# A change to a kernel

A Trainium2 kernel in raw Bass. Each change is traced through the code before it is run; then its result is given, and at the end why.

## The inputs

From the reference program:

~~~python
kernel_name = 'mk_xattn_ffn_d1_seqx_r8_371e19'
~~~

The reference program's inputs, by name, type and shape:

~~~text
x: float32 [32, 64, 128]
ctx_1024: float32 [32, 64, 128]
L0_xattn_Wq: float32 [128, 128]
L0_xattn_bq: float32 [128]
L0_xattn_Wk: float32 [128, 128]
L0_xattn_bk: float32 [128]
L0_xattn_Wv: float32 [128, 128]
L0_xattn_bv: float32 [128]
L0_ffn_gate_w: float32 [128, 8]
L0_ffn_gate_b: float32 [8]
L0_ffn_w1: float32 [8, 128, 1024]
L0_ffn_b1: float32 [8, 1024]
L0_ffn_w2: float32 [8, 512, 128]
L0_ffn_b2: float32 [8, 128]
~~~

## The kernel

This version passes the check below. Parts that the changes do not touch are left out, as marked.

~~~python
from contextlib import ExitStack
import numpy as np
import concourse.bass as bass
from concourse import mybir
F32 = mybir.dt.float32
F32R = mybir.dt.float32r
BF16 = mybir.dt.bfloat16
I32 = mybir.dt.int32
ALU = mybir.AluOpType
ACT = mybir.ActivationFunctionType
AX = mybir.AxisListType.X
P = 128
BATCH, SEQ, D = 32, 64, 128
TOK = BATCH * SEQ
NT = TOK // P
G = NT // 2
SLOTS = SEQ // 2
E = 8
FF = 512
FC = FF // P
CH = 2
XT = 256
MAX_TILES = (CH * TOK - E) // XT + E
HALVES = XT // P
AHEAD = 3
NCOL = HALVES * (MAX_TILES + AHEAD)
HOT_STARTS = (0, NT // 4, NT // 2, NT - NT // 4, NT - NT // 8)
HOT_PARTS = tuple(zip(HOT_STARTS, HOT_STARTS[1:] + (NT,)))
QUAD = D // 4
TURNS = (range(0, 4), range(4, 8), range(8, 12), range(12, 14), range(14, NT))
NEG = -3.0e38
LN_EPS = 1e-5
BACK = ((0, 3), (3, 8), (8, 13), (13, NT))
LOGISTIC_R, LOGISTIC_N = 3.9, 10
_W = [("ident", 128), ("fwd", 2 * 128), ("alt", 2 * 2), ("wave", 1), ("dc", 3 * 128),
      ("inv", 2 * 3 * 128), ("tri", 128), ("ones", 128), ("iota", 128), ("pcol", CH),
      ("rev", E), ("steps", E), ("reset", E * NT), ("dummy", NCOL)]
COL, _at = {}, 0
for _name, _n in _W:
    COL[_name] = (_at, _at + _n)
    _at += _n
NCONST = _at
NFIRST = COL["inv"][0]
FROM_RE = {(0, 0, 0): (0, 1), (0, 0, 1): (2, 1), (1, 0, 0): (2, -1), (1, 0, 1): (0, 1),
           (0, 1, 0): (1, 1), (0, 1, 1): (3, 1), (1, 1, 0): (3, 1), (1, 1, 1): (1, -1)}
FROM_IM = {(0, 0, 0): (1, -1), (0, 0, 1): (3, -1), (1, 0, 0): (3, -1), (1, 0, 1): (1, 1),
           (0, 1, 0): (0, 1), (0, 1, 1): (2, 1), (1, 1, 0): (2, -1), (1, 1, 1): (0, 1)}
def constants():
# ... lines 49 to 51 left out
    mem_scale = 0.4 * dop + 0.3 * ser + 0.3 * nor
    c = np.zeros((P, NCONST), np.float64)
    def put(name, v):
        c[:, COL[name][0]:COL[name][1]] = np.asarray(v, np.float64).reshape(P, -1)
# ... lines 56 to 58 left out
    for b in range(2):
        fwd[b * SEQ:(b + 1) * SEQ, 0, b] = np.cos(ang)
        fwd[b * SEQ:(b + 1) * SEQ, 1, b] = -np.sin(ang)
    put("fwd", np.stack([fwd, fwd * mem_scale], 1))
    alt = np.zeros((P, 2))
    for b in range(2):
        alt[b * SEQ:(b + 1) * SEQ, b] = (-1.0) ** s
    put("alt", np.concatenate([alt, alt * mem_scale], 1))
    freq = np.arange(SEQ, dtype=np.float64)
    cubed = np.exp(3j * 1.5 * np.arctan(np.log(freq + 1e-10)))
    weight = np.array([cubed[0]] + [cubed[j] + np.conj(cubed[SEQ - j]) for j in range(1, SLOTS)])
    turn = weight[:, None] * np.exp(2j * np.pi * np.outer(k, s) / SEQ) / SEQ / 2
    inv = np.zeros((P, 2, 3, P))
    for b in range(4):
        rows, tile, cols = slice(b * SLOTS, (b + 1) * SLOTS), b // 2, slice((b % 2) * SEQ, (b % 2 + 1) * SEQ)
        inv[rows, tile, 0, cols] = turn.real
        inv[rows, tile, 1, cols] = -turn.imag
        inv[rows, tile, 2, cols] = turn.imag
    put("inv", inv)
    lam = np.arange(SEQ) / SEQ
    alpha = float(np.clip(1.0 * (1.0 + 0.5 * (1.5 - 2.0) / 2.0), 0.1, 3.0))
    beta = 2 * 1 + 1 - 2 * 1.5
    wave = np.sin(alpha * lam) * np.cos(-2.0 * lam + beta * lam ** 2)
    put("wave", np.tile(1.0 + 0.1 * wave, 2))
    put("ident", np.eye(P))
    put("tri", np.triu(np.ones((P, P)), 1))
    put("ones", np.ones((P, P)))
    put("iota", np.tile(np.arange(P), (P, 1)))
    put("pcol", np.arange(P)[:, None] + P * np.arange(CH)[None, :])
    put("rev", np.tile(E - np.arange(E), (P, 1)))
    put("steps", np.tile(XT * np.arange(E), (P, 1)))
    reset = np.ones((P, E, NT))
    reset[:, :, 0] = 0
    put("reset", reset)
    put("dummy", CH + CH * TOK + P * np.arange(NCOL)[None, :] + np.arange(P)[:, None])
    dc = np.zeros((P, 3, P))
    for part in range(3):
        for i in range(3):
            dc[3 * part + i, i] = SEQ * (np.arange(P) % SLOTS == 0)
    put("dc", dc)
    nyq = np.zeros((BATCH, NT, P))
    for b in range(BATCH):
        nyq[b, b // 2, (b % 2) * SEQ:(b % 2 + 1) * SEQ] = (-1.0) ** s * cubed[SLOTS].real / SEQ
    return c.astype(np.float32), nyq.reshape(BATCH, -1).astype(np.float32), float(mem_scale)
class Steps:
    def __init__(self, eng, sem):
        self.eng, self.sem, self.n, self.base = eng, sem, 0, 0
    def done(self, ins):
        ins.then_inc(self.sem, 1)
        self.n += 1
    def settle(self):
        self.eng.wait_ge(self.sem, self.base + self.n)
    def enter(self, at, per_body):
        self.start, self.per_body = self.n, per_body
        self.base, self.n = self.start + at * per_body, 0
    def leave(self, times):
        assert self.n == self.per_body, (self.n, self.per_body)
        self.base, self.n = 0, self.start + times * self.per_body
def build(nc, x, ctx_in, wq, bq, wk, bk, wv, bv, gate_w, gate_b, w1, b1, w2, b2, cst, nyq, out, mem_scale):
    xn_dram = nc.dram_tensor("xn_rows", [TOK, D], F32, kind="Internal").ap()
    y_rows = CH * TOK + P * NCOL
    y_dram = nc.dram_tensor("y_rows", [y_rows, D], F32, kind="Internal").ap()
    tiles = lambda ap: ap.rearrange("(t p) d -> p t d", p=P)
    x_t, ctx_t, out_t, xn_t = tiles(x), tiles(ctx_in), tiles(out), tiles(xn_dram)
    with ExitStack() as ctx:
        def sb(name, shape, dt=F32):
            return ctx.enter_context(nc.sbuf_tensor(name, shape, dt))
        def sem(name):
            return ctx.enter_context(nc.semaphore(name))
        const = sb("const", [P, NCONST])
        shared_a = sb("shared_a", [P, NT * P])
        nyq_inv = shared_a
        xq = sb("xq", [P, CH, NT, D])
        x_sb, q_sb = xq[:, 0], xq[:, 1]
        ctx_sb = sb("ctx_sb", [P, NT, D])
        x1_sb = sb("x1_sb", [P, NT, D])
        w_raw = sb("w_raw", [P, 3, D])
        basis = sb("basis", [P, 3, 2, 2 * D])
        bias_col = sb("bias_col", [P, 3])
        bias_part = sb("bias_part", [P, 9], BF16)
        bias_rest = sb("bias_rest", [P, 3])
        ident_b = sb("ident_b", [P, P], BF16)
        warm = sb("warm", [P, 2 * D], BF16)
        shared_b = sb("shared_b", [P, CH * NT * NCOL])
        bbasis = sb("bbasis", [P, 2 * D], BF16)
        dc9 = sb("dc9", [P, 3, P], BF16)
# ... lines 145 to 160 left out
        prod1 = sb("prod1", [P, 4, 256])
        half1 = sb("half1", [P, 4, 128])
        prod2 = sb("prod2", [P, 4, 256])
        half2 = sb("half2", [P, 4, 128])
        mat = sb("mat", [P, 2, 2, 64])
        mat2 = sb("mat2", [P, 2, 2, 64])
        sums = sb("sums", [P, 2, 14 * QUAD])
        q_n = sb("q_n", [BATCH, 128])
        prod_n = sb("prod_n", [BATCH, 2, 256])
        half_n = sb("half_n", [BATCH, 2, 128])
        mat_n = sb("mat_n", [BATCH, 2, 64])
        sums_n = sb("sums_n", [P, 2, 64])
        logit = sb("logit", [P, NT, E])
        logit2 = sb("logit2", [P, NT, E])
        rt = sums[:].rearrange("p a b -> p (a b)")[:, 0:6 * NT * E].rearrange("p (n t e) -> p n t e", n=6, e=E)
        hot = sb("hot", [P, CH, NT, E])
        chosen = sb("chosen", [P, E, NT])
        ranks = sb("ranks", [P, E, NT])
        slot_e = sb("slot_e", [P, E, NT])
        ex = sb("ex", [P, 10, E])
        ex2 = sb("ex2", [P, E, E])
# ... lines 182 to 200 left out
        xT_lo = sb("xT_lo", [P, XT], F32R)
        act, silu = prod1, prod2
        x_now = sb("x_now", [P, HALVES, D])
        y_in = xq[:].rearrange("p j t d -> p (j t) d").rearrange("p (t j) d -> p t j d", j=CH)
        x1T = res = ctx_sb
        x1T_bank = lambda t: t // 4 if t < NT - 2 else 0
        bank = ctx.enter_context(nc.psum_tensor("bank", [P, 8, 512], F32))
        def C(name, rows=P):
            return const[0:rows, COL[name][0]:COL[name][1]]
        def sums_from(m2, s):
            n0 = m2[:, 0].rearrange("p q (c d) -> p q c d", d=QUAD)
            n1 = m2[:, 1].rearrange("p q (c d) -> p q c d", d=QUAD)
            add = s.rearrange("p (q r d) -> p q r d", q=2, d=QUAD)[:, :, 0:5:4]
            sub = s[:, 3 * QUAD:9 * QUAD].rearrange("p (q r d) -> p q r d", q=2, d=QUAD)[:, :, 0:3:2]
            return (add, n0[:, :, ::-1], n1), (sub, n0[:, ::-1, ::-1], n1[:, ::-1])
        const_in, rest_in, ctx_in_s, w_in, small_in = (sem(n) for n in ("const_in", "rest_in", "ctx_in", "w_in", "small_in"))
        x_in = [sem(f"x_in{c}") for c in range(2)]
        bias_in, b1_in, w1_hi_ready, w1_ready = (sem(n) for n in ("bias_in", "b1_in", "w1_hi_ready", "w1_ready"))
        w1_in = [sem(f"w1_in{i}") for i in range(4)]
        ident_ready, bias_split, warm_ready, w1_first_hi = (sem(n) for n in ("ident_ready", "bias_split", "warm_ready", "w1_first_hi"))
        w2_in, nyq_in, padded = sem("w2_in"), sem("nyq_in"), sem("padded")
        w_turned, basis_ready, parts_ready, bias_ready, b1_turned, b1_ready = (
            sem(n) for n in ("w_turned", "basis_ready", "parts_ready", "bias_ready", "b1_turned", "b1_ready"))
        v_step, p_step, a_step = sem("v_step"), sem("p_step"), sem("a_step")
        var_ready, sd_ready, norm_ready, exp_ready, scale_ready = (
            sem(n) for n in ("var_ready", "sd_ready", "norm_ready", "exp_ready", "scale_ready"))
        q_ready, nyq_dft, nyq_spec, nyq_proj, nyq_q, nyq_sums = (
            sem(n) for n in ("q_ready", "nyq_dft", "nyq_spec", "nyq_proj", "nyq_q", "nyq_sums"))
        q_basis_ready, last_sums = sem("q_basis_ready"), sem("last_sums")
        dft_done, spec_ready, qk_done, v_done, prod1_ready, half1_ready, prod2_ready, half2_ready, sums_ready, att_done, x1_ready = (
            sem(n) for n in ("dft_done", "spec_ready", "qk_done", "v_done", "prod1_ready", "half1_ready", "prod2_ready",
                             "half2_ready", "sums_ready", "att_done", "x1_ready"))
        var2_ready, sd2_ready, scale2_ready, xn_ready, xn_out, x1_turned, x1T_ready, gate_done = (
            sem(n) for n in ("var2_ready", "sd2_ready", "scale2_ready", "xn_ready", "xn_out", "x1_turned",
# ... lines 235 to 240 left out
        x_moved, xT_turned, xT_hi_ready, xT_ready, up_done, silu_ready, act_ready, down_done, y_ready = (
            sem(n) for n in ("x_moved", "xT_turned", "xT_hi_ready", "xT_ready", "up_done", "silu_ready", "act_ready", "down_done", "y_ready"))
        lists_taken = sem("lists_taken")
        y_in_s = [sem(f"y_in{c}") for c in range(4)]
        p_ready, second_ready, res_ready, out_done = (sem(n) for n in ("p_ready", "second_ready", "res_ready", "out_done"))
        block = ctx.enter_context(nc.Block())
        @block.sync
        def _(sp):
            for c in range(2):
                sp.dma_start(x_sb[:, 8 * c:8 * c + 8, :], x_t[:, 8 * c:8 * c + 8, :]).then_inc(x_in[c], 16)
            sp.dma_start(ctx_sb[:], ctx_t).then_inc(ctx_in_s, 16)
            sp.wait_ge(x_in[1], 16)
            sp.dma_start(w1_pair[0], w1[0:2].rearrange("e d h -> d e h")).then_inc(w1_in[0], 16)
            sp.dma_start(const[:, NFIRST:], cst[:, NFIRST:]).then_inc(rest_in, 16)
            sp.wait_ge(padded, 3)
            sp.dma_start(nyq_inv[0:BATCH, :], nyq).then_inc(nyq_in, 16)
            def load_w1(i):
                sp.dma_start(w1_pair[i], w1[2 * i:2 * i + 2].rearrange("e d h -> d e h")).then_inc(w1_in[i], 16)
            load_w1(1)
            sp.dma_start(b2_sb[:].rearrange("p e d -> p (e d)"),
                         b2.rearrange("e d -> (e d)").partition_broadcast(P)).then_inc(small_in, 16)
            sp.dma_start(w2_sb[:], w2.rearrange("e (c f) d -> f (e c) d", f=P)).then_inc(w2_in, 16)
            sp.wait_ge(x1_ready, G)
            load_w1(2)
            for c in range(4):
                sp.wait_ge(xn_ready, 4 * (c + 1))
                sp.dma_start(xn_t[:, 4 * c:4 * c + 4, :], q_sb[:, 4 * c:4 * c + 4, :]).then_inc(xn_out, 16)
            sp.wait_ge(xn_out, 64)
            load_w1(3)
            sp.wait_ge(bounds_ready, 1)
            last = sp.value_load(bounds[0:1, E - 1:E], min_val=E, max_val=MAX_TILES)
            for h in range(HALVES):
                sp.wait_ge(scattered[0][h], ((last + 1) // 2) * 16 + 16)
                sp.wait_ge(scattered[1][h], (last // 2) * 16 + 32)
            sp.wait_ge(w1_ready, E)
            y_back = y_dram[0:CH * TOK].rearrange("(p t j) d -> p t j d", t=NT, j=CH)
            for c, (first, end) in enumerate(BACK):
                sp.dma_start(y_in[:, first:end], y_back[:, first:end]).then_inc(y_in_s[c], 16)
            for c, (first, end) in enumerate(BACK):
                sp.wait_ge(res_ready, c + 1)
                sp.dma_start(out_t[:, first:end, :], res[:, first:end, :]).then_inc(out_done, 16)
            sp.wait_ge(out_done, 64)
        @block.scalar
        def _(a):
# ... lines 285 to 293 left out
            nc.scalar.activation(tok[:, 3, :], tok[:, 2, :], ACT.Sqrt).then_inc(sd_ready, 1)
            nc.scalar.activation(tok[:, 6, :], tok[:, 1, :], ACT.Sqrt, scale=float(D)).then_inc(sd_ready, 1)
            nc.scalar.activation(taken_a[:], tok[0:1, 2, 0:1], ACT.Exp)
            a.wait_ge(norm_ready, 1)
# ... lines 298 to 300 left out
            def to_basis(m, table):
                for (r, ri, c), (part, sign) in table.items():
                    at = r * 128 + ri * 64 + c * QUAD
                    nc.scalar.activation(basis[:, :, m, at:at + QUAD], turned[:, :, part * QUAD:(part + 1) * QUAD],
                                         ACT.Copy, scale=float(sign)).then_inc(basis_ready, 1)
            to_basis(0, FROM_RE)
            to_basis(1, FROM_IM)
            def high_part(e):
                if e % 2 == 0:
                    a.wait_ge(w1_in[e // 2], 16)
                nc.scalar.activation(w1_hi[:, e, :], w1_pair[e // 2][:, e % 2, :], ACT.Copy).then_inc(w1_hi_ready, 1)
            a.wait_ge(scale_ready, 1)
            def normalise(tiles):
                for t in tiles:
                    nc.scalar.activation(q_sb[:, t, :], x_sb[:, t, :], ACT.Identity,
                                         bias=tok[:, 10, t:t + 1], scale=tok[:, 9, t:t + 1]).then_inc(q_ready, 1)
            def keep_spectra(g, par):
                a.wait_ge(dft_done, g + 1)
                nc.scalar.activation(spec[:, par].rearrange("p s r n -> p (s r n)"), bank[:, par, :],
                                     ACT.Copy).then_inc(spec_ready, 1)
            def keep_q(g, par):
                a.wait_ge(qk_done, g + 1)
                nc.scalar.activation(q_basis[:, par, :], bank[:, 2 + par, 0:256], ACT.Copy).then_inc(q_basis_ready, 1)
# ... lines 324 to 332 left out
            a.wait_ge(nyq_dft, 1)
            nc.scalar.activation(spec_n[:], bank[:, 7, 0:2 * BATCH], ACT.Copy).then_inc(nyq_spec, 1)
            a.wait_ge(nyq_proj, 1)
            nc.scalar.activation(q_n[:], bank[0:BATCH, 6, 0:128], ACT.Copy).then_inc(nyq_q, 1)
            for e in range(2, 4):
                high_part(e)
# ... lines 339 to 345 left out
            def keep_x1T(n, tiles):
                a.wait_ge(x1_turned, n)
                k = len(tiles)
                nc.scalar.activation(x1T[:, tiles[0]:tiles[0] + k, :].rearrange("p t n -> p (t n)"),
                                     bank[:, x1T_bank(tiles[0]), 0:k * P], ACT.Copy).then_inc(x1T_ready, 1)
# ... lines 351 to 360 left out
            for j in range(CH):
                n = slice(j * NT, (j + 1) * NT)
                a.wait_ge(hot_hi_ready, j + 1)
                nc.scalar.activation(hot_val[:, n, 0, :], hot_hi[:, n], ACT.Copy, scale=C("pcol")[:, j:j + 1]).then_inc(hot_p_ready, 1)
            for t in range(NT):
                nc.scalar.activation(by_choice(hot_val)[:, :, t, 1, :], hot_hi.rearrange("p (j t) c -> p j t c", j=CH)[:, :, t, :],
                                     ACT.Copy, scale=float(t + 1)).then_inc(hot_c_ready, 1)
            for e in range(4, E):
                high_part(e)
            nc.scalar.activation(taken_a[:], C("pcol", 1)[:, 0:1], ACT.Silu)
            def keep_xT_hi(n):
                a.wait_ge(xT_turned, n + 1)
                nc.scalar.activation(xT_hi[:], bank[:, 4, 0:XT], ACT.Copy).then_inc(xT_hi_ready, 1)
# ... lines 374 to 391 left out
        def _(v):
            st = Steps(v, v_step)
            def op(fn, *args, **kw):
                if st.n:
                    st.settle()
                st.done(fn(*args, **kw))
            tt, ts, stt, cp = nc.vector.tensor_tensor, nc.vector.tensor_scalar, nc.vector.scalar_tensor_tensor, nc.vector.tensor_copy
            def ln_moments(part):
                me, mo, ve, vo = (stats[:, part, j] for j in (1, 4, 2, 5))
                st.done(tt(tok[:, 0, part], me, mo, ALU.add))
                st.done(tt(tok[:, 1, part], me, mo, ALU.subtract))
                st.done(tt(tok[:, 2, part], ve, vo, ALU.add))
                st.settle()
                st.done(ts(tok[:, 0, part], tok[:, 0, part], 0.5, None, ALU.mult))
                st.done(tt(tok[:, 1, part], tok[:, 1, part], tok[:, 1, part], ALU.mult))
                op(stt, tok[:, 1, part], tok[:, 1, part], D / 4.0, tok[:, 2, part], ALU.mult, ALU.add)
                st.settle()
                st.done(ts(tok[:, 2, part], tok[:, 1, part], 1.0 / D, LN_EPS, ALU.mult, ALU.add))
                return ts(tok[:, 1, part], tok[:, 1, part], 1.0 / D, None, ALU.mult)
            def ln_rstd(part):
                st.done(nc.vector.reciprocal(tok[:, 4, part], tok[:, 3, part]))
                op(tt, tok[:, 5, part], tok[:, 4, part], tok[:, 4, part], ALU.mult)
                op(tt, tok[:, 5, part], tok[:, 5, part], tok[:, 2, part], ALU.mult)
                op(ts, tok[:, 5, part], tok[:, 5, part], -0.5, 1.5, ALU.mult, ALU.add)
                op(tt, tok[:, 4, part], tok[:, 4, part], tok[:, 5, part], ALU.mult)
            every = slice(0, NT)
            nc.vector.memset(warm[:], 0.0).then_inc(warm_ready, 1)
            for pad in (bbasis[:], nyq_inv[:], sums_n[:].rearrange("p q n -> p (q n)")):
                nc.vector.memset(pad, 0.0).then_inc(padded, 1)
            v.wait_ge(padded, 3)
            for c in range(2):
                v.wait_ge(x_in[c], 16)
                for t in range(8 * c, 8 * c + 8):
                    st.done(nc.vector.bn_stats(stats[:, t, :], x_sb[:, t, :]))
            st.settle()
            ln_moments(every).then_inc(var_ready, 1)
            v.wait_ge(const_in, 16)
            cp(ident_b[:], C("ident")).then_inc(ident_ready, 1)
            cp(dc9[:].rearrange("p i n -> p (i n)"), C("dc")).then_inc(bias_ready, 1)
            v.wait_ge(var_ready, 1)
            v.wait_ge(sd_ready, 2)
# ... lines 433 to 444 left out
            st.settle()
            stt(tok[:, 10, :], tok[:, 9, :], -1.0, tok[:, 0, :], ALU.mult, ALU.mult).then_inc(scale_ready, 1)
            v.wait_ge(parts_ready, 1)
            parts = bank[0:9, 5, 128:256]
# ... lines 449 to 452 left out
            def low_part(e):
                if e < 2:
                    v.wait_ge(w1_first_hi, e + 1)
                else:
                    v.wait_ge(w1_hi_ready, e - 1)
                tt(w1_lo[:, e, :], w1_pair[e // 2][:, e % 2, :], w1_hi[:, e, :].bitcast(F32), ALU.subtract).then_inc(w1_ready, 1)
            v.wait_ge(w1_in[0], 16)
            for e in range(2):
                cp(w1_hi[:, e, :], w1_pair[0][:, e, :]).then_inc(w1_first_hi, 1)
            for e in range(2):
                low_part(e)
            v.wait_ge(b1_turned, 1)
            cp(b1_col[:], bank[:, 3, 0:E * 2 * FC]).then_inc(b1_ready, 1)
            def multiply(left, right, prod, rows=P):
                n = prod.shape[1]
                for j in range(2):
                    l = left[:, :, j * QUAD:(j + 1) * QUAD].unsqueeze(2).to_broadcast([rows, n, 4, QUAD])
                    r = right[:, 128 * j:128 * j + 128].rearrange("p (m c) -> p m c", c=QUAD).unsqueeze(
                        1).to_broadcast([rows, n, 4, QUAD])
                    o = prod[:, :, 128 * j:128 * j + 128].rearrange("p n (m c) -> p n m c", c=QUAD)
                    last = tt(o, l, r, ALU.mult)
                return last
            def combine(half, dst):
                h = half[:].rearrange("p (i q) n -> p i q n", i=2)
                st.done(tt(dst[:, :, 0, :], h[:, :, 0, 0:64], h[:, :, 1, 64:128], ALU.subtract))
                st.done(tt(dst[:, :, 1, :], h[:, :, 0, 64:128], h[:, :, 1, 0:64], ALU.add))
            def residual(g, par):
                v.wait_ge(att_done, g + 1)
                pair = bass.ds(2 * g, 2)
                tt(x1_sb[:, pair, :], x_sb[:, pair, :], bank[:, 6 + par, 0:256].rearrange("p (t d) -> p t d", t=2),
                   ALU.add).then_inc(x1_ready, 1)
            def residual_stats(g):
                v.wait_ge(x1_ready, g + 1)
                for j in range(2):
                    st.done(nc.vector.bn_stats(stats[:, bass.ds(2 * g + j, 1), :], x1_sb[:, bass.ds(2 * g + j, 1), :]))
            def add_halves(prod, half):
                st.done(tt(half[:], prod[:, :, 0:128], prod[:, :, 128:256], ALU.add))
            def stage(g, par, residuals, beside=None):
                qk = bank[:, 2 + par, :].rearrange("p (s n) -> p s n", s=2)
                left = q_basis[:, par, :].rearrange("p (n d) -> p n d", n=4)
                v.wait_ge(q_basis_ready, g + 1)
                multiply(left, qk[:, 1, :], prod1).then_inc(prod1_ready, 1)
                for r, p in residuals:
                    residual(r, p)
                v.wait_ge(prod1_ready, g + 1)
                add_halves(prod1, half1)
                for r, p in residuals:
                    residual_stats(r)
                if beside:
                    beside()
                st.settle()
                combine(half1, mat)
                st.settle()
                if g:
                    v.wait_ge(half2_ready, g)
                v.wait_ge(v_done, g + 1)
                multiply(mat[:].rearrange("p i q d -> p (i q) d"), bank[:, 4 + par, 0:256], prod2).then_inc(prod2_ready, 1)
            stage(0, 0, [])
            stage(1, 1, [])
            def combine_n(dst):
                st.done(tt(half_n[:], prod_n[:, :, 0:128], prod_n[:, :, 128:256], ALU.add))
                st.settle()
                tt(dst[:, 0, :], half_n[:, 0, 0:64], half_n[:, 1, 64:128], ALU.subtract).then_inc(nyq_sums, 1)
                tt(dst[:, 1, :], half_n[:, 0, 64:128], half_n[:, 1, 0:64], ALU.add).then_inc(nyq_sums, 1)
            v.wait_ge(nyq_q, 1)
            st.done(multiply(q_n[:].rearrange("p (n d) -> p n d", n=2), bank[0:BATCH, 6, 256:512], prod_n, BATCH))
            st.settle()
            combine_n(mat_n)
            def nyquist_v():
                v.wait_ge(nyq_sums, 2)
                st.done(multiply(mat_n, bank[0:BATCH, 7, 128:384], prod_n, BATCH))
            stage(2, 0, [], beside=nyquist_v)
            st.settle()
            combine_n(sums_n[0:BATCH])
            stage(3, 1, [(0, 0), (1, 1)])
            v.wait_ge(rest_in, 16)
            st.done(cp(tri_b[:], C("tri")))
            st.done(cp(ones_b[:], C("ones")))
            st.done(cp(iota_b[:], C("iota")))
            for g in range(4, G):
                stage(g, g % 2, [(g - 2, g % 2)])
            v.wait_ge(prod2_ready, G)
            add_halves(prod2, half1)
            st.settle()
            combine(half1, mat)
            st.settle()
            (o, n0, n1), (o2, m0, m1) = sums_from(mat, sums[:, 1])
            tt(o, n0, n1, ALU.add).then_inc(last_sums, 1)
            tt(o2, m0, m1, ALU.subtract).then_inc(last_sums, 1)
            residual(G - 2, 0)
            residual_stats(G - 2)
            residual(G - 1, 1)
            residual_stats(G - 1)
            st.settle()
            ln_moments(every).then_inc(var2_ready, 1)
            by_tile_e = lambda ap: ap.rearrange("p (t e) -> p t e", e=E)
            over_e = lambda ap: ap.unsqueeze(2).to_broadcast([P, NT, E])
            over_t = lambda ap: ap.unsqueeze(1).to_broadcast([P, NT, E])
            rev = over_t(C("rev"))
            v.wait_ge(gate_done, NT + 1)
# ... lines 553 to 557 left out
            st.settle()
            stt(tok[:, 10, :], tok[:, 4, :], -1.0, tok[:, 0, :], ALU.mult, ALU.mult).then_inc(scale2_ready, 1)
            op(tt, logit2[:], logit2[:], over_e(tok[:, 4, :]), ALU.mult)
            v.wait_ge(small_in, 48)
            op(tt, logit[:], logit2[:], gb_sb[:].to_broadcast([P, NT, E]), ALU.add)
            def choose(src, best, onehot):
                op(nc.vector.tensor_reduce, best, src, AX, ALU.max)
                op(tt, rt[:, 0], src, over_e(best), ALU.is_equal)
                op(tt, rt[:, 1], rt[:, 0], rev, ALU.mult)
                op(nc.vector.tensor_reduce, tok[:, 14, :], rt[:, 1], AX, ALU.max)
                op(tt, onehot, rev, over_e(tok[:, 14, :]), ALU.is_equal)
# ... lines 569 to 573 left out
            st.done(tt(chosen[:], by_e(hot[:, 0]), by_e(hot[:, 1]), ALU.add))
            tt(tok[:, 12, :], tok[:, 15, :], tok[:, 11, :], ALU.subtract).then_inc(gap_ready, 1)
            op(nc.vector.tensor_tensor_scan, ranks[:].rearrange("p e t -> p (e t)"), C("reset"),
               chosen[:].rearrange("p e t -> p (e t)"), 0.0, ALU.mult, ALU.add)
            st.settle()
            cp(rowsum[:], ranks[:, :, NT - 1]).then_inc(rowsum_ready, 1)
            v.wait_ge(counted, 1)
            op(cp, ex[:, 0, :], bank[:, 3, E:2 * E])
# ... lines 582 to 585 left out
            op(nc.vector.tensor_tensor_scan, ex[:, 2, :], C("ones")[:, 0:E], ex[:, 1, :], 0.0, ALU.mult, ALU.add)
            op(tt, ex[:, 3, :], ex[:, 2, :], ex[:, 1, :], ALU.subtract)
            cp(bounds[:], ex[:, 2, :]).then_inc(bounds_ready, 1)
            op(stt, ex[:, 4, :], ex[:, 3, :], float(XT), bank[:, 3, 0:E], ALU.mult, ALU.add)
            op(tt, slot_e[:], ranks[:], chosen[:], ALU.subtract)
# ... lines 591 to 622 left out
            st.settle()
            ts(lists_all[:, 0:MAX_TILES + AHEAD, 0, :], by_tile(row[:, 4, :]), 0.0, None, ALU.max).then_inc(rows_ready, 1)
            op(ts, row[:, 5, :], row[:, 5, :], float(NT), -1.0, ALU.mult, ALU.add)
            op(tt, row[:, 5, :], row[:, 5, :], bank[:, 7, NCOL:2 * NCOL], ALU.add)
            op(stt, row[:, 2, :], row[:, 3, :], (CH * NT - 1.0 / P) / CH, row[:, 5, :], ALU.mult, ALU.add)
            st.settle()
            stt(lists_all[:, AHEAD:, 1, :], by_tile(row[:, 2, :]), float(CH), by_tile(row[:, 1, :]), ALU.mult, ALU.add).then_inc(rows_ready, 1)
            def keep_xT(n):
                v.wait_ge(xT_hi_ready, n + 1)
                tt(xT_lo[:], bank[:, 4, 0:XT], xT_hi[:].bitcast(F32), ALU.subtract).then_inc(xT_ready, 1)
            def move_x(n):
                cp(x_now[:], xg[:, bass.ds(n % 2, 1)].rearrange("p o h d -> p (o h) d")).then_inc(x_moved, 1)
            def end_of(e):
                return v.value_load(bounds[0:1, e:e + 1], min_val=e + 1, max_val=MAX_TILES)
# ... lines 637 to 685 left out
        def _(p):
# ... lines 687 to 690 left out
            def chain(fn, *args):
                if st.n:
                    st.settle()
                st.done(fn(*args))
            chain(copy, bias_part[:, 0:3], bias_col[:])
            chain(tt, bias_rest[:], bias_col[:], bias_part[:, 0:3], ALU.subtract)
            chain(copy, bias_part[:, 3:6], bias_rest[:])
            st.settle()
            tt(bias_part[:, 6:9], bias_rest[:], bias_part[:, 3:6], ALU.subtract).then_inc(bias_split, 1)
            def finish(g, par):
                h = half2[:].rearrange("p (i q) n -> p i q n", i=2)
                p.wait_ge(prod2_ready, g + 1)
                tt(half2[:], prod2[:, :, 0:128], prod2[:, :, 128:256], ALU.add).then_inc(half2_ready, 1)
                p.wait_ge(half2_ready, g + 1)
                st.done(tt(mat2[:, :, 0, :], h[:, :, 0, 0:64], h[:, :, 1, 64:128], ALU.subtract))
                st.done(tt(mat2[:, :, 1, :], h[:, :, 0, 64:128], h[:, :, 1, 0:64], ALU.add))
                st.settle()
                if g >= 2:
                    p.wait_ge(att_done, g - 1)
                (o, n0, n1), (o2, m0, m1) = sums_from(mat2, sums[:, par])
                st.done(tt(o, n0, n1, ALU.add))
                tt(o2, m0, m1, ALU.subtract).then_inc(sums_ready, 1)
                st.settle()
            for g in range(G - 1):
                finish(g, g % 2)
            for n, (par, h) in enumerate((par, h) for par, h in ((0, 0), (0, 1), (1, 0), (1, 1), (1, 0), (1, 1))):
                at = CH * TOK + P * HALVES * MAX_TILES + 32 * n
                p.dma_start(y_dram[at:at + 32], const[0:32, 0:D]).then_inc(scattered[par][h], 16)
            p.wait_ge(bounds_ready, 1)
            last = p.value_load(bounds[0:1, E - 1:E], min_val=E, max_val=MAX_TILES)
            p.wait_ge(rows_ready, 1)
            def take_waits(cell):
                tt(taken[:, cell:cell + 1], C("pcol", 1)[:, 0:1], C("pcol", 1)[:, 0:1], ALU.add)
            def gather(par, offsets):
                for h in range(HALVES):
                    nc.gpsimd.indirect_dma_start(
                        out=xg[:, par, h, :], out_offset=None, in_=xn_dram,
                        in_offset=bass.IndirectOffsetOnAxis(ap=offsets[:, h:h + 1], axis=0)).then_inc(gathered[par][h], 16)
            def take_lists(t, par, pair):
                p.wait_ge(x_moved, t + 2)
                for h in range(HALVES):
                    p.wait_ge(scattered[par][h], 16 * pair + 16 * (1 + par))
                nc.gpsimd.tensor_copy(lists_now[:, par], lists_all[:, bass.ds(t + AHEAD, 1)].rearrange(
                    "p o k h -> p (o k) h")).then_inc(lists_taken, 1)
                p.wait_ge(lists_taken, t + 1)
            def scatter(t, par):
                p.wait_ge(y_ready, t + 2)
                take_waits(1)
                for h in range(HALVES):
                    nc.gpsimd.indirect_dma_start(
                        out=y_dram, out_offset=bass.IndirectOffsetOnAxis(ap=lists_now[:, par, 1, h:h + 1], axis=0),
                        in_=y_sb[:, par, h, :], in_offset=None).then_inc(scattered[par][h], 16)
            p.wait_ge(xn_out, 64)
            gather(0, lists_all[:, 0, 0])
# ... lines 745 to 759 left out
        def _(pe):
# ... lines 761 to 765 left out
            def keep_warm(times):
                for _ in range(times):
                    mm(bank[:, 0, 0:256], warm[:, 0:P], warm[:], start=True, stop=True)
# ... lines 769 to 775 left out
            def nyquist(s, src, tiles):
                for t in tiles:
                    if s == 0:
                        pe.wait_ge(q_ready, t + 1)
                    last = mm(bank[:, 7, s * BATCH + 2 * t:s * BATCH + 2 * t + 2], src[:, t, :],
                              C("alt")[:, 2 * s:2 * s + 2], start=True, stop=True, skip_group_check=True)
                return last
# ... lines 783 to 788 left out
            pe.wait_ge(ident_ready, 1)
            mm(bank[0:9, 5, 128:256], bias_part[:], ident_b[:], start=True, stop=True, skip_group_check=True).then_inc(parts_ready, 1)
            pe.wait_ge(b1_in, 16)
            tr(bank[:, 3, 0:E * 2 * FC], b1_rows[:], ident[0:E * 2 * FC, 0:E * 2 * FC]).then_inc(b1_turned, 1)
            def dft(g):
                if g >= 2:
                    pe.wait_ge(spec_ready, g - 1)
                y = bank[:, g % 2, :].rearrange("p (s r n) -> p s r n", s=2, r=2)
                for s, src in ((1, ctx_sb), (0, q_sb)):
                    if s == 0:
                        pe.wait_ge(q_ready, 2 * g + 2)
                    for j in range(2):
                        last = mm(y[:, s, :, 64 * j:64 * j + 64], src[:, 2 * g + j, :],
                                  C("fwd")[:, 128 * s:128 * s + 128].rearrange("p (r n) -> p r n", r=2), start=True, stop=True)
                last.then_inc(dft_done, 1)
            def project(g):
# ... lines 805 to 807 left out
                for i in range(3):
# ... lines 809 to 812 left out
                    src = spec[:, par, min(i, 1)]
                    mm(dst, src[:, 0], basis[:, i, 0, :], start=False, stop=False, skip_group_check=True)
                    last = mm(dst, src[:, 1], basis[:, i, 1, :], start=False, stop=True, skip_group_check=True)
                    if i == 1:
                        last.then_inc(qk_done, 1)
                last.then_inc(v_done, 1)
            def inverse(g):
                if g < G - 1:
                    pe.wait_ge(sums_ready, g + 1)
                else:
                    pe.wait_ge(last_sums, 2)
                if g >= 2:
                    pe.wait_ge(x1_ready, g - 1)
                s = sums[:, g % 2, :].rearrange("p (n d) -> p n d", d=QUAD)
                inv = C("inv").rearrange("p (j m n) -> p j m n", j=2, m=3)
                for j in range(2):
                    at = bank[:, 6 + g % 2, 128 * j:128 * j + 128]
                    o = at.rearrange("p (q d) -> p q d", q=4)
                    mm(at, inv[:, j, 0], sums[:, g % 2, 4 * QUAD:8 * QUAD], start=True, stop=False, skip_group_check=True)
                    mm(o[:, 0:3:2], inv[:, j, 1], s[:, 3:12:8][:, ::-1], start=False, stop=False, skip_group_check=True)
                    mm(o[:, 1:4:2], inv[:, j, 2], s[:, 0:9:8][:, ::-1], start=False, stop=False, skip_group_check=True)
                    last = mm(o, nyq_inv[:, (2 * g + j) * P:(2 * g + j + 1) * P],
                              sums_n[:].rearrange("p q (c d) -> p c q d", d=QUAD), start=False, stop=True, skip_group_check=True)
                last.then_inc(att_done, 1)
            def turn_x1(groups):
                for tiles in groups:
                    for t in tiles:
                        pe.wait_ge(x1_ready, t // 2 + 1)
                        at = (t - tiles[0]) * P
                        last = tr(bank[:, x1T_bank(t), at:at + P], x1_sb[:, t, :], ident)
                    last.then_inc(x1_turned, 1)
            def gate_sum():
                pe.wait_ge(prod2_ready, G - 1)
                pe.wait_ge(small_in, 48)
                mm(bank[:, 4, NT * E:(NT + 1) * E], C("ones"), gw_sb[:], start=True, stop=True).then_inc(gate_done, 1)
            def gate(groups):
                for tiles in groups:
                    pe.wait_ge(x1T_ready, TURNS.index(tiles) + 1)
                    for t in tiles:
                        mm(bank[:, 4, t * E:(t + 1) * E], x1T[:, t, :], gw_sb[:], start=True, stop=True).then_inc(gate_done, 1)
            dft(0)
            nyquist(1, ctx_sb, range(NT - 4, NT))
# ... lines 855 to 866 left out
            for i in range(3):
                dst = bank[0:BATCH, 6, 256 * i:256 * i + 256] if i < 2 else bank[0:BATCH, 7, 128:384]
                n = 256 if i else 128
                last = mm(dst[:, 0:n], spec_n[:, min(i, 1), :], basis[:, i, 0, 0:n], start=True, stop=True)
            last.then_inc(nyq_proj, 1)
            pe.wait_ge(rest_in, 16)
            pe.wait_ge(nyq_in, 16)
            for g in range(1, G):
                if g + 1 < G:
                    project(g + 1)
                if g + 2 < G:
                    dft(g + 2)
                if g == 2:
                    pe.wait_ge(nyq_sums, 4)
                    inverse(0)
                if g == G - 1:
                    pe.wait_ge(prod1_ready, G - 1)
                    keep_warm(2)
                    turn_x1(TURNS[0:3])
                    gate_sum()
                    gate(TURNS[0:2])
                if g >= 2:
                    inverse(g - 1)
# ... lines 890 to 896 left out
            mm(bank[:, 3, 0:E], tri_b[:], rowsum[:], start=True, stop=True)
            mm(bank[:, 3, E:2 * E], ones_b[:], rowsum[:], start=True, stop=True).then_inc(counted, 1)
            pe.wait_ge(bounds_ready, 1)
            ends = [pe.value_load(bounds[0:1, e:e + 1], min_val=e + 1, max_val=MAX_TILES) for e in range(E)]
            pe.wait_ge(hot_p_ready, CH)
            for t in range(NT):
                if t in HOT_STARTS:
# ... lines 904 to 910 left out
            def turn_x():
                for h in range(HALVES):
                    last = tr(bank[:, 4, h * P:(h + 1) * P], x_now[:, h, :], ident)
                last.then_inc(xT_turned, 1)
            def heat(times):
                for _ in range(times):
                    mm(bank[:, 0, 0:256], ident, C("fwd"), start=True, stop=True)
# ... lines 918 to 920 left out
            heat(2)
            pe.wait_ge(w2_in, 16)
            for e in range(E):
                pe.wait_ge(w1_ready, e + 1)
# ... lines 925 to 946 left out
_INS = ["x", "ctx_1024", "L0_xattn_Wq", "L0_xattn_bq", "L0_xattn_Wk", "L0_xattn_bk", "L0_xattn_Wv", "L0_xattn_bv",
        "L0_ffn_gate_w", "L0_ffn_gate_b", "L0_ffn_w1", "L0_ffn_b1", "L0_ffn_w2", "L0_ffn_b2"]
def kernel(**inputs):
# ... lines 950 to 953 left out
    for name in _INS:
# ... lines 955 to 958 left out
        args.append(nc.dram_tensor(f"in_{name}", arr.shape, mybir.dt.from_np(arr.dtype), kind="ExternalInput").ap())
    cst, nyq, mem_scale = constants()
    for name, arr in (("const_table", cst), ("const_nyquist", nyq)):
        arrays[name] = arr
        args.append(nc.dram_tensor(name, arr.shape, F32, kind="ExternalInput").ap())
    out = nc.dram_tensor("out_0", (TOK, D), F32, kind="ExternalOutput").ap()
# ... lines 965 to 968 left out
~~~

## The check

Each version is built for the chip and then run in the instruction-level simulator with its race detector on. The run must end, and the outputs must be finite and agree with the reference within bounds. A version can fail by a data race, a semaphore race, a deadlock, NaN or inf, wrong values, a read of memory that it has not written, or a refusal by the build. The simulator fills memory that was never written with NaN and refuses most reads of bytes that still belong to an earlier tile.

## Change 1, to the kernel above

~~~diff
--- before.py
+++ after.py
@@ -32,8 +32,10 @@
 LN_EPS = 1e-5
 BACK = ((0, 3), (3, 8), (8, 13), (13, NT))
 LOGISTIC_R, LOGISTIC_N = 3.9, 10
+NYQ_SCALE = float(np.exp(3j * 1.5 * np.arctan(np.log(SLOTS + 1e-10))).real) / SEQ
+BF16_ONE = 0x3F80
 _W = [("ident", 128), ("fwd", 2 * 128), ("alt", 2 * 2), ("wave", 1), ("dc", 3 * 128),
-      ("inv", 2 * 3 * 128), ("tri", 128), ("ones", 128), ("iota", 128), ("pcol", CH),
+      ("inv", 2 * 2 * 128), ("tri", 128), ("ones", 128), ("iota", 128), ("pcol", CH),
       ("rev", E), ("steps", E), ("reset", E * NT), ("dummy", NCOL)]
 COL, _at = {}, 0
 for _name, _n in _W:
@@ -68,12 +70,11 @@
     cubed = np.exp(3j * 1.5 * np.arctan(np.log(freq + 1e-10)))
     weight = np.array([cubed[0]] + [cubed[j] + np.conj(cubed[SEQ - j]) for j in range(1, SLOTS)])
     turn = weight[:, None] * np.exp(2j * np.pi * np.outer(k, s) / SEQ) / SEQ / 2
-    inv = np.zeros((P, 2, 3, P))
+    inv = np.zeros((P, 2, 2, P))
     for b in range(4):
         rows, tile, cols = slice(b * SLOTS, (b + 1) * SLOTS), b // 2, slice((b % 2) * SEQ, (b % 2 + 1) * SEQ)
         inv[rows, tile, 0, cols] = turn.real
         inv[rows, tile, 1, cols] = -turn.imag
-        inv[rows, tile, 2, cols] = turn.imag
     put("inv", inv)
     lam = np.arange(SEQ) / SEQ
     alpha = float(np.clip(1.0 * (1.0 + 0.5 * (1.5 - 2.0) / 2.0), 0.1, 3.0))
@@ -96,10 +97,11 @@
         for i in range(3):
             dc[3 * part + i, i] = SEQ * (np.arange(P) % SLOTS == 0)
     put("dc", dc)
-    nyq = np.zeros((BATCH, NT, P))
-    for b in range(BATCH):
-        nyq[b, b // 2, (b % 2) * SEQ:(b % 2 + 1) * SEQ] = (-1.0) ** s * cubed[SLOTS].real / SEQ
-    return c.astype(np.float32), nyq.reshape(BATCH, -1).astype(np.float32), float(mem_scale)
+    signs = np.zeros((P, NT, P), np.uint16)
+    for part in range(3):
+        for b in range(BATCH):
+            signs[part * BATCH + b, b // 2, (b % 2) * SEQ:(b % 2 + 1) * SEQ] = BF16_ONE + 0x8000 * (s % 2)
+    return c.astype(np.float32), signs.reshape(P, -1).view(np.float32), float(mem_scale)
 class Steps:
     def __init__(self, eng, sem):
         self.eng, self.sem, self.n, self.base = eng, sem, 0, 0
@@ -127,7 +129,7 @@
             return ctx.enter_context(nc.semaphore(name))
         const = sb("const", [P, NCONST])
         shared_a = sb("shared_a", [P, NT * P])
-        nyq_inv = shared_a
+        nyq_inv = shared_a[:, 0:NT * P // 2]
         xq = sb("xq", [P, CH, NT, D])
         x_sb, q_sb = xq[:, 0], xq[:, 1]
         ctx_sb = sb("ctx_sb", [P, NT, D])
@@ -169,7 +171,10 @@
         prod_n = sb("prod_n", [BATCH, 2, 256])
         half_n = sb("half_n", [BATCH, 2, 128])
         mat_n = sb("mat_n", [BATCH, 2, 64])
-        sums_n = sb("sums_n", [P, 2, 64])
+        sums_n = sb("sums_n", [BATCH, 2, 64])
+        nyq_parts = sb("nyq_parts", [P, 2, 64], BF16)
+        nyq_mid = sb("nyq_mid", [BATCH, 2, 64], BF16)
+        nyq_rest = sb("nyq_rest", [BATCH, 2, 64])
         logit = sb("logit", [P, NT, E])
         logit2 = sb("logit2", [P, NT, E])
         rt = sums[:].rearrange("p a b -> p (a b)")[:, 0:6 * NT * E].rearrange("p (n t e) -> p n t e", n=6, e=E)
@@ -207,18 +212,28 @@
         bank = ctx.enter_context(nc.psum_tensor("bank", [P, 8, 512], F32))
         def C(name, rows=P):
             return const[0:rows, COL[name][0]:COL[name][1]]
-        def sums_from(m2, s):
-            n0 = m2[:, 0].rearrange("p q (c d) -> p q c d", d=QUAD)
-            n1 = m2[:, 1].rearrange("p q (c d) -> p q c d", d=QUAD)
-            add = s.rearrange("p (q r d) -> p q r d", q=2, d=QUAD)[:, :, 0:5:4]
-            sub = s[:, 3 * QUAD:9 * QUAD].rearrange("p (q r d) -> p q r d", q=2, d=QUAD)[:, :, 0:3:2]
-            return (add, n0[:, :, ::-1], n1), (sub, n0[:, ::-1, ::-1], n1[:, ::-1])
+        def mat_steps(half, m2):
+            h = half[:].rearrange("p (i q) (r c d) -> p i q r c d", i=2, r=2, d=QUAD)
+            m = m2[:].rearrange("p i r (c d) -> p i (r c) d", d=QUAD)
+            return ((m[:, 0, 0:2], h[:, 0, 0, 0], h[:, 0, 1, 1], ALU.subtract),
+                    (m[:, 0, 2:4], h[:, 0, 0, 1, ::-1], h[:, 0, 1, 0, ::-1], ALU.add),
+                    (m[:, 1, 2:4], h[:, 1, 0, 1], h[:, 1, 1, 0], ALU.add),
+                    (m[:, 1, 0], h[:, 1, 0, 0, 1], h[:, 1, 1, 1, 1], ALU.subtract),
+                    (m[:, 1, 1], h[:, 1, 1, 1, 0], h[:, 1, 0, 0, 0], ALU.subtract))
+        def sum_steps(m2, s):
+            n0, n1 = (m2[:, i].rearrange("p r (c d) -> p (r c) d", d=QUAD) for i in range(2))
+            at = s.rearrange("p (n d) -> p n d", d=QUAD)
+            pairs = lambda n: n.rearrange("p (r c) d -> p r c d", r=2)
+            add = s[:, 0:6 * QUAD].rearrange("p (r c d) -> p r c d", r=2, d=QUAD)[:, :, 0:3:2]
+            return ((add, pairs(n0), pairs(n1), ALU.add),
+                    (at[:, 6:9:2], n1[:, 0:2], n0[:, 0:2], ALU.subtract),
+                    (at[:, 1:8:6][:, ::-1], n0[:, 2:4], n1[:, 2:4], ALU.subtract))
         const_in, rest_in, ctx_in_s, w_in, small_in = (sem(n) for n in ("const_in", "rest_in", "ctx_in", "w_in", "small_in"))
         x_in = [sem(f"x_in{c}") for c in range(2)]
         bias_in, b1_in, w1_hi_ready, w1_ready = (sem(n) for n in ("bias_in", "b1_in", "w1_hi_ready", "w1_ready"))
         w1_in = [sem(f"w1_in{i}") for i in range(4)]
         ident_ready, bias_split, warm_ready, w1_first_hi = (sem(n) for n in ("ident_ready", "bias_split", "warm_ready", "w1_first_hi"))
-        w2_in, nyq_in, padded = sem("w2_in"), sem("nyq_in"), sem("padded")
+        w2_in, nyq_in, padded, nyq_split = sem("w2_in"), sem("nyq_in"), sem("padded"), sem("nyq_split")
         w_turned, basis_ready, parts_ready, bias_ready, b1_turned, b1_ready = (
             sem(n) for n in ("w_turned", "basis_ready", "parts_ready", "bias_ready", "b1_turned", "b1_ready"))
         v_step, p_step, a_step = sem("v_step"), sem("p_step"), sem("a_step")
@@ -252,8 +267,7 @@
             sp.wait_ge(x_in[1], 16)
             sp.dma_start(w1_pair[0], w1[0:2].rearrange("e d h -> d e h")).then_inc(w1_in[0], 16)
             sp.dma_start(const[:, NFIRST:], cst[:, NFIRST:]).then_inc(rest_in, 16)
-            sp.wait_ge(padded, 3)
-            sp.dma_start(nyq_inv[0:BATCH, :], nyq).then_inc(nyq_in, 16)
+            sp.dma_start(nyq_inv, nyq).then_inc(nyq_in, 16)
             def load_w1(i):
                 sp.dma_start(w1_pair[i], w1[2 * i:2 * i + 2].rearrange("e d h -> d e h")).then_inc(w1_in[i], 16)
             load_w1(1)
@@ -416,9 +430,9 @@
                 op(tt, tok[:, 4, part], tok[:, 4, part], tok[:, 5, part], ALU.mult)
             every = slice(0, NT)
             nc.vector.memset(warm[:], 0.0).then_inc(warm_ready, 1)
-            for pad in (bbasis[:], nyq_inv[:], sums_n[:].rearrange("p q n -> p (q n)")):
+            for pad in (bbasis[:], nyq_parts[:].rearrange("p q n -> p (q n)")):
                 nc.vector.memset(pad, 0.0).then_inc(padded, 1)
-            v.wait_ge(padded, 3)
+            v.wait_ge(padded, 2)
             for c in range(2):
                 v.wait_ge(x_in[c], 16)
                 for t in range(8 * c, 8 * c + 8):
@@ -523,7 +537,14 @@
                 st.done(multiply(mat_n, bank[0:BATCH, 7, 128:384], prod_n, BATCH))
             stage(2, 0, [], beside=nyquist_v)
             st.settle()
-            combine_n(sums_n[0:BATCH])
+            combine_n(sums_n)
+            v.wait_ge(nyq_sums, 4)
+            st.done(ts(nyq_parts[0:BATCH], sums_n[:], NYQ_SCALE, None, ALU.mult))
+            op(stt, nyq_rest[:], sums_n[:], NYQ_SCALE, nyq_parts[0:BATCH], ALU.mult, ALU.subtract)
+            op(cp, nyq_mid[:], nyq_rest[:])
+            st.settle()
+            cp(nyq_parts[BATCH:2 * BATCH], nyq_mid[:]).then_inc(nyq_split, 1)
+            tt(nyq_parts[2 * BATCH:3 * BATCH], nyq_rest[:], nyq_mid[:], ALU.subtract).then_inc(nyq_split, 1)
             stage(3, 1, [(0, 0), (1, 1)])
             v.wait_ge(rest_in, 16)
             st.done(cp(tri_b[:], C("tri")))
@@ -534,11 +555,11 @@
             v.wait_ge(prod2_ready, G)
             add_halves(prod2, half1)
             st.settle()
-            combine(half1, mat)
-            st.settle()
-            (o, n0, n1), (o2, m0, m1) = sums_from(mat, sums[:, 1])
-            tt(o, n0, n1, ALU.add).then_inc(last_sums, 1)
-            tt(o2, m0, m1, ALU.subtract).then_inc(last_sums, 1)
+            for step in mat_steps(half1, mat):
+                st.done(tt(*step))
+            st.settle()
+            for step in sum_steps(mat, sums[:, 1, 0:9 * QUAD]):
+                tt(*step).then_inc(last_sums, 1)
             residual(G - 2, 0)
             residual_stats(G - 2)
             residual(G - 1, 1)
@@ -698,19 +719,20 @@
             st.settle()
             tt(bias_part[:, 6:9], bias_rest[:], bias_part[:, 3:6], ALU.subtract).then_inc(bias_split, 1)
             def finish(g, par):
-                h = half2[:].rearrange("p (i q) n -> p i q n", i=2)
                 p.wait_ge(prod2_ready, g + 1)
                 tt(half2[:], prod2[:, :, 0:128], prod2[:, :, 128:256], ALU.add).then_inc(half2_ready, 1)
                 p.wait_ge(half2_ready, g + 1)
-                st.done(tt(mat2[:, :, 0, :], h[:, :, 0, 0:64], h[:, :, 1, 64:128], ALU.subtract))
-                st.done(tt(mat2[:, :, 1, :], h[:, :, 0, 64:128], h[:, :, 1, 0:64], ALU.add))
+                for step in mat_steps(half2, mat2):
+                    st.done(tt(*step))
                 st.settle()
                 if g >= 2:
                     p.wait_ge(att_done, g - 1)
-                (o, n0, n1), (o2, m0, m1) = sums_from(mat2, sums[:, par])
-                st.done(tt(o, n0, n1, ALU.add))
-                tt(o2, m0, m1, ALU.subtract).then_inc(sums_ready, 1)
+                add, sub_re, sub_im = sum_steps(mat2, sums[:, par, 0:9 * QUAD])
+                st.done(tt(*add))
+                st.done(tt(*sub_re))
                 st.settle()
+                tt(*sub_im).then_inc(sums_ready, 1)
+                p.wait_ge(sums_ready, g + 1)
             for g in range(G - 1):
                 finish(g, g % 2)
             for n, (par, h) in enumerate((par, h) for par, h in ((0, 0), (0, 1), (1, 0), (1, 1), (1, 0), (1, 1))):
@@ -820,19 +842,19 @@
                 if g < G - 1:
                     pe.wait_ge(sums_ready, g + 1)
                 else:
-                    pe.wait_ge(last_sums, 2)
+                    pe.wait_ge(last_sums, 3)
                 if g >= 2:
                     pe.wait_ge(x1_ready, g - 1)
-                s = sums[:, g % 2, :].rearrange("p (n d) -> p n d", d=QUAD)
-                inv = C("inv").rearrange("p (j m n) -> p j m n", j=2, m=3)
+                inv = C("inv").rearrange("p (j m n) -> p j m n", j=2, m=2)
+                signs = nyq_inv.bitcast(BF16)
+                at = lambda j: bank[:, 6 + g % 2, 128 * j:128 * j + 128]
                 for j in range(2):
-                    at = bank[:, 6 + g % 2, 128 * j:128 * j + 128]
-                    o = at.rearrange("p (q d) -> p q d", q=4)
-                    mm(at, inv[:, j, 0], sums[:, g % 2, 4 * QUAD:8 * QUAD], start=True, stop=False, skip_group_check=True)
-                    mm(o[:, 0:3:2], inv[:, j, 1], s[:, 3:12:8][:, ::-1], start=False, stop=False, skip_group_check=True)
-                    mm(o[:, 1:4:2], inv[:, j, 2], s[:, 0:9:8][:, ::-1], start=False, stop=False, skip_group_check=True)
-                    last = mm(o, nyq_inv[:, (2 * g + j) * P:(2 * g + j + 1) * P],
-                              sums_n[:].rearrange("p q (c d) -> p c q d", d=QUAD), start=False, stop=True, skip_group_check=True)
+                    mm(at(j), inv[:, j, 0], sums[:, g % 2, 0:4 * QUAD], start=True, stop=False, skip_group_check=True)
+                    mm(at(j), inv[:, j, 1], sums[:, g % 2, 5 * QUAD:9 * QUAD], start=False, stop=False, skip_group_check=True)
+                pe.wait_ge(nyq_split, 2)
+                for j in range(2):
+                    last = mm(at(j).rearrange("p (q d) -> p q d", q=4), signs[:, (2 * g + j) * P:(2 * g + j + 1) * P],
+                              nyq_parts[:].rearrange("p q (c d) -> p c q d", d=QUAD), start=False, stop=True, skip_group_check=True)
                 last.then_inc(att_done, 1)
             def turn_x1(groups):
                 for tiles in groups:
@@ -877,7 +899,6 @@
                 if g + 2 < G:
                     dft(g + 2)
                 if g == 2:
-                    pe.wait_ge(nyq_sums, 4)
                     inverse(0)
                 if g == G - 1:
                     pe.wait_ge(prod1_ready, G - 1)
~~~

### Trace

1. Hunks, in order.
 - Constants: `NYQ_SCALE` and `BF16_ONE` are added, and `inv` shrinks from three matrices to two.
 - `constants()`: `inv[.., 2, ..]` is dropped, and the Nyquist table becomes bf16 signs viewed as fp32, shape [128, 1024].
 - Buffers: `nyq_inv` becomes half of `shared_a`, `sums_n` gets 32 partitions, and `nyq_parts`, `nyq_mid`, `nyq_rest` are new.
 - `sums_from` becomes `mat_steps` and `sum_steps`; semaphore `nyq_split` is new.
 - SP: the wait on `padded` goes and the DMA covers all of `nyq_inv`. Vector: memsets go from three to two, and the wait is 2.
 - Vector: a three-way split of `sums_n` is added after `combine_n`, and the last group uses the new steps with three increments of `last_sums`.
 - Pool: `finish` uses the new steps and ends with a wait on `sums_ready`.
 - PE: `inverse` is regrouped in banks 6 and 7, and `pe.wait_ge(nyq_sums, 4)` before `inverse(0)` goes.

2. Tables. Three parts by 32 batches put signs on rows 0..95; rows 96..127 are zero. Values are 0x3F80 or 0xBF80, which are +1 and -1. 2048 uint16 per row view as 1024 fp32, which matches `shared_a[:, 0:NT * P // 2]`. The last slice, (2*7+1)*128 to 2048, ends at the table's end. `NYQ_SCALE` is the old factor `cubed[SLOTS].real / SEQ`. Space: `nyq_parts` and `nyq_mid` take 256 bytes each, `nyq_rest` 512, and `const` gives back 1024, so there is no growth.

3. Does dropping the `padded` wait leave the SP DMA racing a memset? The `nyq_inv` memset is gone too, and the DMA writes every row of the half that is read. PE waits `pe.wait_ge(nyq_in, 16)` before the loop. Two memsets remain, and `v.wait_ge(padded, 2)` matches. Waits on `padded` in left-out lines cannot be seen and are not guessed at.

4. Is the algebra of the new layout right? With N0, N1 the combined matrices, `mat_steps` stores n0 = [re0, re1, im1, im0] and n1 = [re1, -re0, im0, im1]. `add` goes to slots 0, 2, 3, 5: N0re0+N1re1, N0re1-N1re0, N0im1+N1im0, N0im0+N1im1. The second step fills slots 6 and 8: N1re1-N0re0 and -N1re0-N0re1. The third goes to slots 7 and 1: N0im1-N1im0 and N0im0-N1im1.
 The old code multiplied turn.real by [N0re0+N1re1, N0im0-N1im1, N0re1-N1re0, N0im1+N1im0]; the new slots 0..3 are the same. The old imaginary terms were -imag on N0im0+N1im1 and N0im1-N1im0 (outputs 0, 2), and +imag on N0re0-N1re1 and N0re1+N1re0 (outputs 1, 3). With -imag alone on slots 5..8 the signs agree. All nine slots are written. The algebra closes.

5. Pool ordering. `mat2` is settled before `sum_steps`; `sums[:, par]` is rewritten at g=2 only after `att_done` reaches 1; `p.wait_ge(sums_ready, g + 1)` keeps the next trip's `mat2` writes behind `sub_im`. One increment per trip remains, so `sums_ready` ends at 7. On Vector, three steps give `last_sums` 3, and `pe.wait_ge(last_sums, 3)` meets it. For g=7, `sums[:, 1]` was last read by `inverse(5)`; `residual(5, 1)` in stage 7 waited for `att_done` 6. Closed.

6. Split. `v.wait_ge(nyq_sums, 4)` guards `sums_n`. `op` settles before `nyq_rest` and before `nyq_mid`; `st.settle()` precedes the last two writes. Rows 0..31, 32..63 and 64..95 are then written, and rows 96..127 hold the memset's zeros. Each two-input instruction has both inputs on quadrant 0, so the Vector quadrant rule in the Trainium skill's VectorE page is kept. Both last writes increment `nyq_split`, and PE waits for 2. The three bf16 parts together carry about fp32 precision.

7. The removed wait on `nyq_sums`. It ordered `inverse(0)` in bank 6 after Vector's read of `bank[0:BATCH, 6, 256:512]` and after ACT's copy of `bank[0:BATCH, 6, 0:128]`. Now `inverse(0)` starts in `bank[:, 6, 0:256]` after `sums_ready` 1, which follows stage 0 only. Is another order visible? Vector's read comes after stage 1. `project(3)` and `dft(4)` go before `inverse(0)` on PE, but the waits of `project` are partly left out. The Vector read and the PE writes touch disjoint columns of one bank. So a bank collision is possible on the printed lines; but `project(3)` and `dft(4)` take many fp32 matmuls, during which a 256-column Vector multiply would normally finish. For bank 7, `inverse(1)` comes after `inverse(0)`'s `pe.wait_ge(nyq_split, 2)`, which follows `nyquist_v`. That part closes.

8. Accumulation groups in `inverse`, g=0, bank 6. The old loop ran each j to its end: start, two adds, then the Nyquist add, so j=0 was finished before j=1's start. The new issue order is:
 - j=0: `mm(at(j), inv[:, j, 0], ..., start=True, stop=False` on columns 0..127, then `inv[:, j, 1]` with `start=False`.
 - j=1: the same pair on columns 128..255, again with `start=True`.
 - After the wait: the Nyquist matmul for j=0, `start=False`, then for j=1.
 Does j=1's start disturb j=0's open group? The Trainium skill's PSUM page states that a first matmul clears the written bits of the whole 2 KiB bank on the quadrants it writes, not only of its own columns. Both outputs cover 128 partitions of one bank, so j=1's start clears the bits of columns 0..127 while their data stays.

9. Following it: the j=0 Nyquist matmul finds clear bits and overwrites. Columns 0..127 then hold only the Nyquist term; both turn.real and turn.imag products are lost. j=1's bits stand after its own start, so its Nyquist term adds correctly. The next trips, g=3 in bank 7 and g=7 in bank 7, repeat this with the same columns. `skip_group_check=True` is on every one of these matmuls, so the printed code asks for group nesting not to be checked.

10. Reach of the loss. `residual` adds `bank[:, 6 + par, 0:256]` as two tiles to `x_sb`. Tile 2g of every group, the even tiles 0, 2, .., 14, gets a wrong attention term. That is half of all tokens, and it flows into `x1_sb`, the layer norm, the expert choice and `out`. The data is finite: the bytes were all written, and the overwrite replaces them with finite values.

11. Remaining operands. The stationary signs and the moving `nyq_parts` are both bf16, with a moving pattern of three free dims as before. bf16 products into the fp32 bank are legal for TensorE. `nyq_inv.bitcast(BF16)` changes element size; whether the builder accepts that on a slice is not shown, and nothing printed speaks against it.

12. Weighing. The clear bits of step 8 hold on every schedule, because PE matmuls run in program order. The bank 6 overlap of step 7 depends on timing and on left-out waits, and its columns are disjoint for Vector. The forecast is that the run ends with finite outputs in which the even tiles lack their main attention term, so the values differ from the reference; a report of a race in bank 6 is the second possibility.

Verdict before the run: it gives wrong values (chance of passing: 6 in 100).

### Result

The version failed with a data race.

~~~text
PsumBankConflict: PSUM bank conflict (core 0): PE WRITE(bank) and the earlier DVE READ(bank) both use PSUM bank 6, partitions 0-31, and nothing orders them: the earlier instruction is DVE instruction #80 and engine PE is only synchronized with DVE instructions through #78.
Prior Instruction I-725 : DVE TensorTensor out=[dt.float32@prod_n_set+128:[[512, 32], [256, 2], [1, 128]]] in=[dt.float32@q_n_set+32:[[128, 32], [64, 2], [0, 4], [1, 32]], dt.float32@bank_set+3456:[[4096, 32], [0, 2], [1, 128]]] op=AluOpType.mult  update:S[v_step]++1
Current Instruction I-2252 :  PE Matmult wait:S[sums_ready]>=1 out=[dt.float32@bank_set+3072:[[4096, 128], [1, 128]]] in=[dt.float32@sums_set:[[896, 128], [1, 128]], dt.float32@const_set+773:[[1867, 128], [1, 128]]] start_tensor_calc=True stop_tensor_calc=False tile_size=(128, 128) tile_position=(0, 0) 
~~~

## Trying a fix

Step 7 found it: DVE #80, reading `q_n` and bank 6, is unordered before `inverse(0)`'s first write; PE knows DVE only through #78. `nyq_sums` 2 supplies that order. Steps 8 and 9's lost j=0 sum also needs each group finished before the next start.

~~~diff
--- before.py
+++ after.py
@@ -852,6 +852,5 @@
                     mm(at(j), inv[:, j, 0], sums[:, g % 2, 0:4 * QUAD], start=True, stop=False, skip_group_check=True)
                     mm(at(j), inv[:, j, 1], sums[:, g % 2, 5 * QUAD:9 * QUAD], start=False, stop=False, skip_group_check=True)
-                pe.wait_ge(nyq_split, 2)
-                for j in range(2):
+                    pe.wait_ge(nyq_split, 2)
                     last = mm(at(j).rearrange("p (q d) -> p q d", q=4), signs[:, (2 * g + j) * P:(2 * g + j + 1) * P],
                               nyq_parts[:].rearrange("p q (c d) -> p c q d", d=QUAD), start=False, stop=True, skip_group_check=True)
@@ -900,4 +899,5 @@
                     dft(g + 2)
                 if g == 2:
+                    pe.wait_ge(nyq_sums, 2)
                     inverse(0)
                 if g == G - 1:
~~~

Both counted increments come after Vector settles #80; increments 3 and 4 follow Vector's own wait for 2, so the early count is safe. Stage 2 needs nothing from `inverse(0)`, so `nyq_split` cannot deadlock there. Each half now finishes its sum before another start clears the bank's bits. The split, the new layout and three `last_sums` increments stay. The remaining risk is a later fault in left-out lines, which the first report hid. Chance of passing: 85 in 100.

The patched version passed the check.

The run bears out both hunks together, not either alone; the patched version was not run on a chip. The wait cures the race, and the regrouping keeps j=0's sum by the written-bit rule. It gives up issuing j=1's first two matmuls ahead of the `nyq_split` wait. "also needs each group finished" is too strong: `start=(j == 0)` on the first matmul would keep the change's order, since j=0's start clears the whole bank's bits.

## Why change 1 failed

The rule goes by bank and 32-partition quadrant, whatever the columns; the Trainium skill's PSUM page states it. Before the change `pe.wait_ge(nyq_sums, 4)` ordered the read ahead of `inverse(0)`; the new wait inside `inverse` comes after the first matmuls.

On a chip nothing orders the two, so an overlap would raise `PSUM_COLLISION` and corrupt data; whether the timing overlaps is not run.

The trace in hindsight. Step 7 found the pair and then discounted it: "a 256-column Vector multiply would normally finish". Duration was taken for order, and step 12 added that the columns are "disjoint for Vector", which the rule does not ask. A race detector needs no overlap to occur.

Step 12 therefore ranked the faults wrongly: the conflict arises at the first matmul of `inverse(0)`, while a wrong value shows only in the outputs.

Steps 8 to 10, the second `start=True` clearing the written bits of j=0, follow from the page that step 8 cites. That fault was not seen in a run, since the race stopped the version first, and the patched version does not have it. Step 9's "The next trips, g=3" skips trips; every g from 1 to 7 repeats it. Step 4's "All nine slots are written" is false too: the three steps write slots 0, 2, 3, 5, then 6, 8, then 7, 1, so slot 4 stays unwritten, which is harmless because the matmuls read only slots 0..3 and 5..8.

To carry over. When a PE wait is removed or moved behind the first matmul of a PSUM bank, list every earlier Vector or Scalar access, read or write, to that bank and quadrant that it covered, in whatever columns, and find a chain of waits that still orders each; elapsed work is no order.
